# A change to a kernel

A Trainium2 kernel in raw Bass for eight cores. Each change is traced through the code before it is run; then its result is given, and at the end why.

## The inputs

The reference program's inputs, by name, type and shape, before any split over the cores:

~~~text
L0_attn_x: float32 [8, 256, 128]
L0_attn_Wq: float32 [16, 64, 128]
L0_attn_Wk: float32 [16, 64, 128]
L0_attn_Wv: float32 [16, 64, 128]
L0_attn_Wo: float32 [128, 1024]
L0_attn_bo: float32 [128]
L0_ffn_Wqkv: float32 [6, 128, 3072]
L0_ffn_q_scale: float32 [6, 64]
L0_ffn_k_scale: float32 [6, 64]
L0_ffn_Wo: float32 [6, 1024, 128]
L0_ffn_ln_g: float32 [6, 128]
L0_ffn_ln_b: float32 [6, 128]
L0_ffn_W1: float32 [6, 128, 682]
L0_ffn_b1: float32 [6, 682]
L0_ffn_W2: float32 [6, 341, 128]
L0_ffn_b2: float32 [6, 128]
L0_c: float32 [8, 128]
L0_wmod: float32 [128, 768]
L1_attn_Wq: float32 [128, 1024]
L1_attn_Wk: float32 [128, 1024]
L1_attn_Wv: float32 [128, 1024]
L1_attn_Wo: float32 [1024, 128]
L1_ffn_w_gate: float32 [352, 128]
L1_ffn_w_up: float32 [352, 128]
L1_ffn_w_down: float32 [128, 352]
L1_c: float32 [8, 128]
L1_wmod: float32 [128, 768]
~~~

## The kernel

This version passes the check below. Parts that the changes do not touch are left out, as marked.

~~~python
from contextlib import ExitStack
import numpy as np
import concourse.bass as bass
from concourse import mybir
ALU = mybir.AluOpType
ACT = mybir.ActivationFunctionType
AX = mybir.AxisListType
F32 = mybir.dt.float32
BF16 = mybir.dt.bfloat16
P = 128
NCORES = 8
S = 256
DH = 64
PAIRS = 8
INNER = PAIRS * P
# ... lines 16 to 22 left out
FIRST = 8
# ... lines 24 to 29 left out
HALF = S // 2
QUADS = PAIRS // 2
ITEMS = DEPTH * 2 * QUADS
QUARTER = DH // 4
ROTARY_ORDER = np.concatenate([np.arange(a, a + QUARTER) for a in (0, DH // 2, QUARTER, 3 * QUARTER)])
# ... lines 35 to 39 left out
        self.n += 1
        instruction.then_inc(self.sem, 1)
        self.e.wait_ge(self.sem, self.base + self.n)
def build(nc, xT, cT, wmod, bo, w0, w1, wl, f1, f2, cols, tabs, mask, mats, wgu, wd, out):
    ctx = ExitStack()
    with ctx:
        def sb(name, shape, dt=F32):
            return ctx.enter_context(nc.sbuf_tensor(name, shape, dt))
        def sem(name):
            return ctx.enter_context(nc.semaphore(name))
        X = sb("X", [P, S])
        R = sb("R", [P, S])
        H = sb("H", [P, S])
        WB = sb("WB", [P, 4 * INNER])
        WL = sb("WL", [P, 2, 4 * INNER])
        W1 = sb("W1", [P, 2, 2 * FI])
        W2 = sb("W2", [P, 2, 3, P])
        XS = sb("XS", [P, 2, 1 + S])
        RM = sb("RM", [P, 1 + S])
        CO = sb("CO", [P, DEPTH * NV])
        TAB = sb("TAB", [P, 4, S])
        LT = sb("LT", [P, 2, 4, S])
        MSK = sb("MSK", [P, 2, P])
        MSKB = sb("MSKB", [P, 2, 2 * P], BF16)
        MAT = sb("MAT", [P, 5, P])
        IDB = sb("IDB", [P, P], BF16)
        CT = sb("CT", [P, 2])
        CE = sb("CE", [P, 2])
        CR = sb("CR", [P, 2])
        MOD = sb("MOD", [P, 2, 6])
        MT = sb("MT", [P, 2, 2])
        BO = sb("BO", [P, 1])
        KC = sb("KC", [P, 4])
        xc = sb("xc", [P, S])
        xq = sb("xq", [P, S])
        WM = sb("WM", [P, 2, 6 * P])
        t1, rt, qk, sq = (sb(v, [P, 2, 4 * HALF]) for v in ("t1", "rt", "qk", "sq"))
        lpt = sb("lpt", [P, 2, 4 * DH])
        lk = sb("lk", [P, PAIRS, WIN + S])
        lv_ = sb("lv", [P, 2, 2, INNER])
        c2 = sb("c2", [P, HALF])
        rstd = sb("rstd", [P, HALF])
        xg = sb("xg", [P, HALF])
        hl = sb("hl", [P, HALF])
        hg = sb("hg", [P, 3, HALF])
        ga = sb("ga", [P, 3, HALF])
        rl = sb("rl", [P, 2, 260])
        rn = sb("rn", [P, 2, 260])
        qz = sb("qz", [P, PAIRS, 2, S])
        kT = sb("kT", [P, PAIRS, S])
        vb = sb("vb", [P, PAIRS, 2, P])
        mx = sb("mx", [P, 2, 16])
        bm = sb("bm", [P, 2, 16])
        LIM = sb("LIM", [P, 16])
        sm = sb("sm", [P, 2, 16])
        rq = sb("rq", [P, 4, 4])
        nb = sb("nb", [P, 2, 4])
        rs = sb("rs", [P, 2, 16])
        dl = sb("dl", [P, 2, 16])
        al = sb("al", [P, 2, 16])
        ls = sb("ls", [P, 2, 16])
        wt = sb("wt", [P, 2, 16])
        SH = sb("SH", [P, 6 * 1024])
        def share(at, *shape):
            names = "abcd"[:len(shape)]
            return SH[:, at:at + int(np.prod(shape))].rearrange(
                f"p ({' '.join(names)}) -> p {' '.join(names)}", **dict(zip(names, shape)))
        s1 = share(0, 2, 1024)
        pe_ = share(2048, 2, 1024)
        pn = share(4096, 2, 1024)
        pt = lv_[:, :, :, :].rearrange("p l j d -> p (l j d)")[:, 0:8 * S].rearrange(
            "p (a h k n) -> p a h k n", a=2, h=2, k=2)
        ot = sb("ot", [P, 2, S])
        WG = sb("WG", [P, 3, 2, P])
        WD = sb("WD", [P, QI])
        mag, sgn, low, high = t1, rt, sq, qk
        blk = sb("blk", [P, 2, 3, QI // BLOCK])
        tok = sb("tok", [P, S])
        diag, rows = hg[:, 0:2, :], ga[:, 0:2, :]
        dev = sb("dev", [P, 2])
        idle = sb("idle", [P, P], BF16)
        hid, act_ = (WL[:, 0, i * 2 * QI:(i + 1) * 2 * QI].rearrange("p (j n) -> p j n", j=2) for i in range(2))
        h3 = share(0, 3, S)
        hT = share(3 * S, S)
        WGT = share(4 * S, 2, QI)
        WDT = share(4 * S + 2 * QI, 3, P)
        PS = ctx.enter_context(nc.psum_tensor("PS", [P, 8, 512], F32))
        s_x = sem("s_x")
        s_mat = [sem("s_mat0"), sem("s_mat1")]
        s_ct = sem("s_ct")
        s_bo = sem("s_bo")
        s_wm = [sem("s_wm0"), sem("s_wm1")]
        s_co = sem("s_co")
        s_wb = [sem(f"s_wb{i}") for i in range(QUADS)]
        s_kc = sem("s_kc")
        s_wq = sem("s_wq")
        s_out = sem("s_out")
        s_early = sem("s_early")
# ... lines 138 to 184 left out
        g_qev = sem("g_qev")
        g_vev = sem("g_vev")
        g_sc = sem("g_sc")
        g_d = sem("g_d")
# ... lines 189 to 228 left out
        COUNTERS = [g_av, g_d, g_exp, g_mx, g_oev, g_pn, g_pta, g_ptv, g_qev, g_qk, g_res, g_sc, g_tp,
# ... lines 230 to 232 left out
        B_EARLY = 0, 4
        HALVES = slice(0, HALF), slice(HALF, S)
# ... lines 235 to 237 left out
        def ln_centre(e, call, ready, count, c=slice(0, S)):
            e.wait_ge(ready, count)
            e.matmul(PS[:, B_LN, c], CENTRE, X[:, c], start=True, stop=True).then_inc(n_cen, 1)
        def ln_variance(e, call, c=slice(0, S)):
            e.wait_ge(n_sq, call + 1)
            e.matmul(PS[:, B_LN, S + c.start:S + c.stop], MEAN, xq[:, c], start=True, stop=True).then_inc(n_var, 1)
        def ln_square(e, call, c=slice(0, S)):
            e.wait_ge(n_cen, call + 1)
            e.activation(xq[:, c], PS[:, B_LN, c], ACT.Square).then_inc(n_sq, 1)
        def ln_deviation(e, call, c=slice(0, S)):
# ... lines 248 to 251 left out
        def ln_apply(e, call, k, scale, offset, c=slice(0, S)):
# ... lines 253 to 259 left out
            else:
                for h in range(2):
                    r = slice(h * DH, (h + 1) * DH)
# ... lines 263 to 273 left out
        def rows_act(e):
            e.wait_ge(n_row, 1)
            e.activation(rows[:, :, :], PS[:, 7, 0:2 * P].rearrange("p (i n) -> p i n", i=2), ACT.Copy)
        def tokens_pe(e):
            e.wait_ge(g_res, FIRST + 2)
            for c in HALVES:
                i = e.matmul(PS[:, B_LN, c], X[:, c], CENTRE, start=True, stop=True)
            i.then_inc(n_cen, 1)
        def tokens_act(e):
            e.wait_ge(n_cen, 5)
            for j, c in enumerate(HALVES):
                i = e.activation(xq[:, c], PS[:, B_LN, c], ACT.Square, accum_out=dev[:, j:j + 1])
            i.then_inc(n_sq, 1)
            e.wait_ge(n_sq, 5)
            e.activation(dev[:, :], dev[:, :], ACT.Ln, bias=KC[:, 2:3], scale=1.0 / P).then_inc(n_ln, 1)
            e.wait_ge(n_ln, 5)
            e.activation(dev[:, :], dev[:, :], ACT.Exp, scale=-0.5).then_inc(n_rs, 1)
        def tokens_dve(e):
            e.wait_ge(n_rs, 5)
            for j, c in enumerate(HALVES):
                i = e.scalar_tensor_tensor(out=xc[:, c], in0=PS[:, B_LN, c], scalar=dev[:, j:j + 1], in1=rows[:, 0, :],
                                           op0=ALU.mult, op1=ALU.mult)
                i.then_inc(n_xn, 1)
            for j, c in enumerate(HALVES):
                e.wait_ge(n_xn, 5 + j)
                e.tensor_tensor(tok[:, c], xc[:, c], rows[:, 1, :], ALU.add).then_inc(n_h, 1)
        def mod_pe(e, k, columns, bank):
            for j in columns:
                i = e.matmul(PS[:, bank, j:j + 1], WM[:, k, j * P:(j + 1) * P], CE[:, k:k + 1],
                             start=True, stop=True)
            i.then_inc(s_m, 1)
        def mod_dve(e, chain, k, bank, a, b):
            chain(e.tensor_copy(MOD[:, k, a:b], PS[:, bank, a:b]))
            for j in range(a, b):
                g = MOD[:, k, j:j + 1]
                sg, ab = MT[:, 0:1, j // 3], MT[:, 1:2, j // 3]
                if j % 3 == 1:
                    chain(e.tensor_scalar(g, g, 1.0, None, ALU.add))
                if j % 3 == 2:
                    e.tensor_scalar(sg, g, 0.0, 2.0, ALU.is_ge, ALU.mult)
                    chain(e.scalar_tensor_tensor(out=ab, in0=g, scalar=-1.0, in1=g, op0=ALU.mult, op1=ALU.max))
                    e.tensor_scalar(sg, sg, -1.0, None, ALU.add)
                    chain(e.tensor_scalar(ab, ab, 0.25, None, ALU.max))
                    chain(e.tensor_tensor(g, sg, ab, ALU.mult))
        NS, LAST = PAIRS, 12
        HEADS = [(i // 2, slice(i % 2 * DH, (i % 2 + 1) * DH), slice(i * WIN, (i + 1) * WIN)) for i in range(4)]
        BY_VECTOR = 2
        OPS, BEHIND = 14, 8
        WEIGHTS_FROM, WEIGHTS_PER_STEP = 4, 2
        WEIGHTS_ABS, WEIGHTS_SIGN = (1, 7), (6, 13)
        ZEROED = 9
        def steps(e, base, stages, beside=None):
            for s in range(NS + LAST):
                for stage, lag in stages:
                    if 0 <= s - lag < NS:
                        stage(s - lag, base + s - lag)
                if beside is not None:
                    beside(s)
        def place(n):
            l, r = divmod(n, 2 * QUADS)
            return l, r // QUADS, r % QUADS
        def rounds(order, after=()):
            for r in range(2 * DEPTH + 4):
                for stage, times, offset in order:
                    n, count = times * r + offset, times * 2 * DEPTH
                    if stage in after:
                        n, count = n - count, times
                    if 0 <= n < count:
                        stage(n)
        B_NORM, B_SCORE, B_V, B_WO, B_FFN = 2, 4, 5, 6, 7
        B_VALUES = B_NORM, B_NORM + 1
        def local_pe(e):
            before = dict(values=0, norms=0, project_v=0, hidden=0)
            def project(n):
                l, j, g = place(n)
                if g == 0:
                    if j == 0:
                        e.wait_ge(s_wl[l % 2], 16 * (l // 2 + 1))
                    if n == 0:
                        e.wait_ge(n_h, 2)
                    if l:
                        e.wait_ge(f_out, 2 * (l - 1) + j + 1)
                if n >= 2:
                    e.wait_ge(s_t1, n - 1)
                x = XS[:, l % 2, j * HALF:(j + 1) * HALF]
                for i in range(4):
                    w = i // 2 * INNER + (2 * g + i % 2) * P
                    m = e.matmul(PS[:, n % 2, i * HALF:(i + 1) * HALF], WL[:, l % 2, w:w + P], x,
                                 start=True, stop=True)
                m.then_inc(s_qk, 1)
            def project_v(n):
                l, j, g = place(n)
                if g % 2 == 0:
                    v = n // 2
                    if v:
                        e.wait_ge(s_vev, v)
                    if before["hidden"]:
                        e.wait_ge(f_gu, 3 * before["hidden"])
                    before["project_v"] += 1
# ... lines 373 to 393 left out
            def scores(n):
# ... lines 395 to 399 left out
                e.matmul(PS[:, B_SCORE, 0:4 * DH], IDB[:, :], MSKB[:, j, :], start=True, stop=False,
                         skip_group_check=True)
                for u in range(4):
                    for c, r, q in HEADS:
                        a = j * HALF + u * WIN
                        i = e.matmul(PS[q, B_SCORE, u * DH:(u + 1) * DH],
# ... lines 406 to 409 left out
            def values(n):
# ... lines 411 to 418 left out
                blocks_ = [(j, b, b * DH + WIN, DH if b < 3 else WIN, b * WIN) for b in range(4)]
                if j:
                    blocks_.append((0, 3, 0, WIN, 0))
                for s, (k, b, a, w, o) in enumerate(blocks_):
                    d = b * 4 * DH + g * DH
                    for c, r, q in HEADS:
                        i = e.matmul(PS[r, B_VALUES[c], o:o + w], lv_[q, l % 2, k, d:d + DH], lpt[q, p, a:a + w],
# ... lines 426 to 479 left out
            def early(t):
# ... lines 481 to 488 left out
                e.matmul(PS[:, B_EARLY[t % 2], 0:HALF], WB[:, t * P:(t + 1) * P], H[:, c], start=True, stop=True)
                e.matmul(PS[:, B_EARLY[t % 2], HALF:2 * HALF], WB[:, INNER + t * P:INNER + (t + 1) * P], H[:, c],
                         start=True, stop=True)
                e.matmul(PS[:, B_EARLY[t % 2], 2 * HALF:3 * HALF], H[:, c],
# ... lines 493 to 503 left out
        def local_act(e):
# ... lines 505 to 510 left out
            def evac_v(n):
                l, j, g = place(n)
                if g % 2 == 0:
# ... lines 514 to 517 left out
                    e.activation(v[:, :, g // 2 * P:(g // 2 + 1) * P],
                                 PS[:, B_V, :].rearrange("p (b m) -> p b m", b=4), ACT.Copy).then_inc(s_vev, 1)
# ... lines 520 to 529 left out
            def exps(n, h):
                p = n % 2
                if h == 0:
                    e.wait_ge(s_nb, n + 1)
                    if n >= 2:
                        e.wait_ge(s_pn, n - 1)
                        e.wait_ge(s_rs, n - 1)
                for u in (2 * h, 2 * h + 1):
                    x = e.activation(pe_[:, p, u * DH:(u + 1) * DH], PS[:, B_SCORE, u * DH:(u + 1) * DH],
                                     ACT.Exp, bias=nb[:, p, u:u + 1], scale=rq[:, n % 4, u:u + 1],
                                     accum_out=sm[:, p, u:u + 1])
                if h:
                    x.then_inc(s_exp, 1)
            def exps_low(n):
                exps(n, 0)
            def exps_high(n):
                exps(n, 1)
            def evac(n):
                p = n % 2
                e.wait_ge(s_av, n + 1)
                if n >= 2:
                    e.wait_ge(s_wo, n - 1)
                a, b = B_VALUES
                e.activation(ot[:, p, :].rearrange("p (c n) -> p c n", c=2), PS[:, a:b + 1, 0:HALF],
                             ACT.Copy).then_inc(s_oev, 1)
            def spread(f):
                e.wait_ge(f_cen, f + 1)
                e.activation(c2[:, :], PS[:, B_FFN, 0:HALF], ACT.Square).then_inc(f_sq, 1)
            def deviation(f):
                e.wait_ge(f_var, f + 1)
                e.activation(rstd[:, :], PS[:, B_FFN, 0:HALF], ACT.Ln, bias=KC[:, 2:3]).then_inc(f_ln, 1)
                e.wait_ge(f_ln, f + 1)
                e.activation(rstd[:, :], rstd[:, :], ACT.Exp, scale=-0.5).then_inc(f_rs, 1)
            def gate_table(f):
                e.preload_act_table_set("gelu_and_others")
            def gates(f):
                l = f // 2
                e.wait_ge(f_gate, f + 1)
                if f:
                    e.wait_ge(f_gu, 3 * f)
                for i, (o, w) in enumerate(FCH):
                    b = l * NV + C_B1G + i
                    e.activation(ga[0:w, i, :], PS[0:w, B_FFN, i * HALF:(i + 1) * HALF], ACT.Gelu,
                                 bias=CO[0:w, b:b + 1]).then_inc(f_ge, 1)
                e.preload_act_table_set("natural_log_exp_and_others")
            def half_square(n):
                ln_square(e, 2, HALVES[0])
            def half_deviation(n):
                ln_deviation(e, 2, HALVES[0])
            def evac_early(t):
                e.wait_ge(s_early, t + 1)
                for h in range(2):
                    r = slice(h * DH, (h + 1) * DH)
                    e.activation(qz[r, t, h, 0:HALF], PS[r, B_EARLY[t % 2], 0:HALF], ACT.Copy)
                e.activation(kT[:, t, 0:HALF], PS[:, B_EARLY[t % 2], HALF:2 * HALF], ACT.Copy)
                e.activation(vb[:, t, 0, :], PS[:, B_EARLY[t % 2], 2 * HALF:3 * HALF], ACT.Copy).then_inc(s_eev, 1)
            def magnitudes(n):
                e.wait_ge(s_add, ITEMS)
                quant_act(e, 2 + n)
                quant_sign(e, 2 + n)
            rounds([
                (norms, 4, -1), (exps_high, 4, -2), (evac_v, 4, -1), (evac_early, 8, -2), (evac, 4, -3),
                (squares, 4, 0), (magnitudes, 2, 0), (exps_low, 4, -1), (norms, 4, 0), (half_square, 1, 0),
                (exps_high, 4, -1), (evac_early, 8, -1), (evac_v, 4, 0), (half_deviation, 1, 0), (evac, 4, -2),
                (evac_early, 8, 0), (squares, 4, 1), (exps_low, 4, 0), (norms, 4, 1), (exps_high, 4, 0),
                (evac_v, 4, 1), (evac, 4, -1), (evac_early, 8, 1), (magnitudes, 2, 1), (squares, 4, 2),
                (exps_low, 4, 1), (exps_high, 4, 1), (evac_early, 8, 2), (spread, 1, -1), (norms, 4, 2),
                (evac_early, 8, 3), (evac_v, 4, 2), (deviation, 1, -1), (gate_table, 1, -1), (squares, 4, 3),
                (evac, 4, 0), (evac_early, 8, 4), (gates, 1, -1), (exps_low, 4, 2), (evac_early, 8, 5)],
                (evac_early, magnitudes, half_square, half_deviation))
        def local_dve(e):
            def partners(n):
                p = n % 2
                e.wait_ge(s_qk, n + 1)
                if n >= 2:
                    e.wait_ge(s_add, n - 1)
                e.stream_shuffle(rt[:, p, :], PS[:, p, :], PARTNERS).then_inc(s_sh, 1)
            def rotary(n):
                l, j, g = place(n)
                p = n % 2
                e.wait_ge(s_sq, n + 1)
                if n % (2 * QUADS) == 0:
                    e.wait_ge(s_lt, 4 * (l + 1))
                table = LT[:, l % 2, 0:2, j * HALF:(j + 1) * HALF].unsqueeze(2).broadcast_to([P, 2, 2, HALF])
                e.tensor_tensor(t1[:, p, :].rearrange("p (i c n) -> p i c n", i=2, c=2),
                                PS[:, p, :].rearrange("p (i c n) -> p i c n", i=2, c=2), table,
                                ALU.mult).then_inc(s_t1, 1)
            def keys(n):
                l, j, g = place(n)
                p = n % 2
                e.wait_ge(s_rn, n + 1)
                if n >= 4:
                    e.wait_ge(s_exp, n - 3)
                e.tensor_scalar(rq[:, n % 4, :], rn[:, p, 2 * HALF:2 * HALF + 4], 1e12, None, ALU.min)
                e.wait_ge(s_add, n + 1)
                e.scalar_tensor_tensor(out=lk[:, 2 * g:2 * g + 2, WIN + j * HALF:WIN + (j + 1) * HALF],
                                       in0=rn[:, p, 0:2 * HALF].rearrange("p (c n) -> p c n", c=2), scalar=1e12,
                                       in1=qk[:, p, 2 * HALF:4 * HALF].rearrange("p (c n) -> p c n", c=2),
                                       op0=ALU.min, op1=ALU.mult).then_inc(s_kn, 1)
            def maxima(n):
                p = n % 2
                e.wait_ge(s_sc, n + 1)
                e.tensor_reduce(mx[:, p, 0:4], PS[:, B_SCORE, 0:4 * DH].rearrange("p (u k) -> p u k", u=4),
# ... lines 633 to 636 left out
            def sums(n):
# ... lines 638 to 642 left out
            def turn(n):
# ... lines 644 to 647 left out
                e.transpose(lpt[:, p, :], pn[:, p, 0:4 * DH]).then_inc(s_pt, 1)
            def middle(f):
# ... lines 650 to 653 left out
                for h in range(2):
                    r, a = slice(h * DH, (h + 1) * DH), j * HALF + h
                    i = e.tensor_tensor(RM[r, a:a + HALF], PS[r, B_WO, 0:HALF], XS[r, l % 2, a:a + HALF], ALU.add)
                i.then_inc(f_mid, 1)
            def gains(f):
                l = f // 2
                e.wait_ge(f_sq, f + 1)
                e.tensor_scalar(xg[:, :], PS[:, B_FFN, 0:HALF], CO[:, l * NV + C_G:l * NV + C_G + 1], None,
                                ALU.mult).then_inc(f_xg, 1)
            def normed(f):
                l = f // 2
                e.wait_ge(f_rs, f + 1)
                e.tensor_tensor(xg[:, :], xg[:, :], rstd[:, :], ALU.mult).then_inc(f_n, 1)
                e.wait_ge(f_n, f + 1)
                e.tensor_scalar(hl[:, :], xg[:, :], CO[:, l * NV + C_B:l * NV + C_B + 1], None,
                                ALU.add).then_inc(f_h, 1)
            def gated(f):
                l = f // 2
                e.wait_ge(f_a, f + 1)
                for i, (o, w) in enumerate(FCH):
                    b = l * NV + C_B1A + i
                    e.wait_ge(f_ge, 3 * f + i + 1)
                    if f:
                        e.wait_ge(f_y, f)
                    e.scalar_tensor_tensor(out=hg[0:w, i, :], in0=PS[0:w, B_V, i * HALF:(i + 1) * HALF],
                                           scalar=CO[0:w, b:b + 1], in1=ga[0:w, i, :],
                                           op0=ALU.add, op1=ALU.mult).then_inc(f_gu, 1)
            def finish(f):
                l, j = divmod(f, 2)
                e.wait_ge(f_y, f + 1)
                for h in range(2):
                    r, a = slice(h * DH, (h + 1) * DH), j * HALF + h
                    out = XS[r, (l + 1) % 2, a:a + HALF] if l + 1 < DEPTH else R[r, j * HALF:(j + 1) * HALF]
                    i = e.scalar_tensor_tensor(out=out, in0=PS[r, B_FFN, 0:HALF],
                                               scalar=CO[r, l * NV + C_B2:l * NV + C_B2 + 1],
                                               in1=RM[r, a:a + HALF], op0=ALU.add, op1=ALU.add)
                i.then_inc(f_out, 1)
            def join(n):
                e.wait_ge(f_out, 2 * DEPTH - 1 + n)
                c = HALVES[n]
                e.scalar_tensor_tensor(out=X[:, c], in0=R[:, c], scalar=MOD[:, 0, 5:6], in1=X[:, c],
                                       op0=ALU.mult, op1=ALU.add).then_inc(l_res, 1)
            def half_apply(n):
                ln_apply(e, 2, 1, 1, 0, HALVES[0])
            def quantize(n):
                if n == 0:
                    e.wait_ge(s_ssq, ITEMS)
                    e.wait_ge(s_sc, ITEMS)
                for o in range(4 * n, 4 * n + 4):
                    quant(e, 2 + o // OPS, o % OPS)
            rounds([
                (partners, 4, 0), (quantize, 7, -1), (sums, 4, -2), (join, 2, 0), (maxima, 4, -1), (rotary, 4, 0),
                (quantize, 7, 0), (turn, 4, -2), (keys, 4, 0), (sums, 4, -1),
                (partners, 4, 1), (half_apply, 1, 0), (maxima, 4, 0), (rotary, 4, 1), (turn, 4, -1),
                (keys, 4, 1), (sums, 4, 0), (partners, 4, 2), (maxima, 4, 1),
                (quantize, 7, 1), (quantize, 7, 2), (middle, 1, -1), (rotary, 4, 2), (turn, 4, 0),
                (quantize, 7, 3), (sums, 4, 1), (gains, 1, -1), (quantize, 7, 4), (keys, 4, 2),
                (partners, 4, 3), (normed, 1, -1), (maxima, 4, 2), (quantize, 7, 5), (rotary, 4, 3),
                (gated, 1, -1), (turn, 4, 1), (finish, 1, -1), (join, 2, 1), (keys, 4, 3)],
                (quantize, join, half_apply))
        def rotary_table(e, l, i):
            if l >= 2:
                e.wait_ge(s_t1, (l - 1) * 2 * QUADS)
            c = l * NV + (C_QS, C_KS, C_QSR, C_KSR)[i]
            e.tensor_scalar(LT[:, l % 2, i, :], TAB[:, i, :], CO[:, c:c + 1], None, ALU.mult).then_inc(s_lt, 1)
        def local_pool(e):
            def table(n):
                if n >= 4:
                    rotary_table(e, n // 4, n % 4)
            def rotated(n):
                l, j, g = place(n)
                p = n % 2
                if n % (2 * QUADS) == 0:
                    e.wait_ge(s_lt, 4 * (l + 1))
                e.wait_ge(s_sh, n + 1)
                table = LT[:, l % 2, 2:4, j * HALF:(j + 1) * HALF].unsqueeze(2).broadcast_to([P, 2, 2, HALF])
                x = rt[:, p, :].rearrange("p (i c n) -> p i c n", i=2, c=2)
                e.tensor_tensor(x, x, table, ALU.mult).then_inc(s_t2, 1)
            def add(n):
                p = n % 2
                e.wait_ge(s_t1, n + 1)
                e.wait_ge(s_t2, n + 1)
                if n >= 2:
                    e.wait_ge(s_sc, n - 1)
                e.tensor_tensor(qk[:, p, :], t1[:, p, :], rt[:, p, :], ALU.add).then_inc(s_add, 1)
            def divide(n):
                p = n % 2
                e.wait_ge(s_rs, n + 1)
                if n >= 2:
                    e.wait_ge(s_pt, n - 1)
                e.tensor_tensor(pn[:, p, 0:256].rearrange("p (g k) -> p g k", g=4),
                                pe_[:, p, 0:256].rearrange("p (g k) -> p g k", g=4),
                                rs[:, p, 0:4].unsqueeze(2).broadcast_to([P, 4, DH]), ALU.mult).then_inc(s_pn, 1)
            def signs(n):
                quant_pool(e, 2 + n)
            rounds([
                (rotated, 4, 0), (add, 4, 0), (table, 2, 4), (divide, 4, -1), (rotated, 4, 1), (add, 4, 1),
                (table, 2, 5), (signs, 2, 0), (divide, 4, 0), (rotated, 4, 2), (signs, 2, 1), (add, 4, 2),
                (divide, 4, 1), (rotated, 4, 3), (add, 4, 3), (divide, 4, 2)],
                (signs,))
        def score_bank(k, n, j):
            return 1 + (2 * n + j) % 3 if k else 2 + j
        def new_values(k):
            return PS[:, 0, S:S + P] if k else PS[:, 1, 0:S]
        def block_pe(e, k):
            new = slice(k * HALF, S)
            def project(t, n):
                if t == 0:
                    e.wait_ge(n_h, 3 * k + 1)
                    if k:
                        e.wait_ge(s_eev, PAIRS)
                if t % 2 == 0:
                    e.wait_ge(s_wb[t // 2], (k + 1) * 16)
                e.wait_ge(g_qev, FIRST + n)
                if k:
                    e.wait_ge(g_vev, FIRST + n)
                c = new
                e.matmul(PS[:, 0, c], WB[:, t * P:(t + 1) * P], H[:, c], start=True, stop=True)
                e.matmul(PS[:, 0, S + c.start:2 * S], WB[:, INNER + t * P:INNER + (t + 1) * P], H[:, c],
                         start=True, stop=True).then_inc(g_qk, 1)
            def project_v(t, n):
                if t == 0:
                    e.wait_ge(n_h, 3 * k + 1)
                if t % 2 == 0:
                    e.wait_ge(s_wb[t // 2], (k + 1) * 16)
                e.wait_ge(g_vev, FIRST + n)
                if k:
                    e.wait_ge(g_qev, FIRST + n)
                for j in range(k, 2):
                    i = e.matmul(new_values(k)[:, (j - k) * P:(j - k + 1) * P], H[:, j * P:(j + 1) * P],
                                 WB[:, 2 * INNER + t * P:2 * INNER + (t + 1) * P],
                                 start=True, stop=True)
                i.then_inc(g_vp, 1)
            def scores(t, n):
                p = t % 2
                if n == 0:
                    e.wait_ge(s_pz, ZEROED)
                e.wait_ge(g_qev, FIRST + n + 1)
                for j in range(2):
                    e.wait_ge(g_d, FIRST + 2 * n + j - 1 - k)
                    for h in range(2):
                        i = e.matmul(PS[:, score_bank(k, n, j), h * S:(h + 1) * S], qz[:, t, h, j * P:(j + 1) * P],
                                     kT[:, t, :], start=True, stop=True)
                    i.then_inc(g_sc, 1)
            def turn(t, n):
                p = t % 2
                e.wait_ge(g_pn, FIRST + n + 1)
                e.wait_ge(g_pta, FIRST + n)
                e.wait_ge(g_ptv, FIRST + n)
                for h in range(2):
                    for kt in range(2):
                        for j in range(2):
                            o = kt * S + j * P
                            c = (2 * j + h) * S + kt * P
                            i = e.transpose(PS[:, 4 + h, o:o + P], pn[:, p, c:c + P], IDN)
                i.then_inc(g_tp, 1)
            def values(t, n):
                p = t % 2
                e.wait_ge(g_pta, FIRST + n + 1)
                e.wait_ge(g_ptv, FIRST + n + 1)
                e.wait_ge(g_oev, FIRST + n)
                for h in range(2):
                    for kt in range(2):
                        i = e.matmul(PS[h * DH:(h + 1) * DH, 6, 0:S],
                                     vb[:, t, kt, h * DH:(h + 1) * DH], pt[:, p, h, kt, :],
                                     start=(kt == 0), stop=(kt == 1), skip_group_check=True)
                i.then_inc(g_av, 1)
            def project_out(t, n):
                p = t % 2
                e.wait_ge(g_oev, FIRST + n + 1)
                if t == 0:
                    e.wait_ge(g_res, FIRST + k)
                i = e.matmul(PS[:, 7, 0:S], WB[:, 3 * INNER + t * P:3 * INNER + (t + 1) * P],
                             ot[:, p, :], start=(t == 0), stop=(t == NS - 1))
                i.then_inc(g_wo, 1)
            def fill(s):
                if k == 0 and s == 8:
                    keep_warm(e, 0, 30)
            order = ([(scores, 1), (project, 0), (project_v, 0), (project_out, 6), (values, 4), (turn, 3)],
                     [(scores, 1), (project_v, 0), (project, 0), (project_out, 7), (values, 5), (turn, 4)])[k]
            steps(e, k * NS, order, fill)
        def block_act(e, k):
            new = slice(k * HALF, S)
            def evac_qk(t, n):
                e.wait_ge(g_qk, FIRST + n + 1)
                if k:
                    e.wait_ge(g_vp, FIRST + n + 1)
                    e.wait_ge(g_sc, FIRST + 2 * (n - PAIRS + 1))
                for h in range(2):
                    r = slice(h * DH, (h + 1) * DH)
                    e.activation(qz[r, t, h, new], PS[r, 0, new], ACT.Copy)
                e.activation(kT[:, t, new], PS[:, 0, S + new.start:2 * S], ACT.Copy).then_inc(g_qev, 1)
            def evac_v(t, n):
                e.wait_ge(g_vp, FIRST + n + 1)
                e.wait_ge(g_av, FIRST + n - 7)
                if k:
                    e.wait_ge(g_qk, FIRST + n + 1)
                e.activation(vb[:, t, k:, :], new_values(k).rearrange("p (j d) -> p j d", d=P),
                             ACT.Copy).then_inc(g_vev, 1)
            def exps(t, n):
                p = t % 2
                e.wait_ge(g_d if k else g_mx, FIRST + (2 * n + 2 if k else n + 1))
                e.wait_ge(g_pn, FIRST + n - 1)
                e.wait_ge(g_w, FIRST + n - 1)
                if k == 0:
                    for g in range(4):
                        i = e.activation(pe_[:, p, g * S:(g + 1) * S], s1[:, p, g * S:(g + 1) * S],
                                         ACT.Exp, bias=nb[:, p, g:g + 1], scale=SC0,
                                         accum_out=sm[:, p, g:g + 1])
                    i.then_inc(g_exp, 1)
                else:
                    a, d = (v[:, p, :].rearrange("p (g k) -> p g k", k=4)[:, :, 1:4] for v in (al, dl))
                    e.activation(a, d, ACT.Exp, scale=DH ** -0.5)
                    e.activation(pe_[:, p, :], s1[:, p, :], ACT.Exp,
                                 scale=DH ** -0.5).then_inc(g_exp, 1)
            def evac_pt(t, n):
                p = t % 2
                e.wait_ge(g_tp, FIRST + n + 1)
                e.wait_ge(g_av, FIRST + n - 1)
                e.activation(pt[:, p, 0, :, :].rearrange("p a n -> p (a n)"), PS[:, 4, :],
                             ACT.Copy).then_inc(g_pta, 1)
                if k and t < PAIRS - BY_VECTOR:
                    e.activation(pt[:, p, 1, :, :].rearrange("p a n -> p (a n)"), PS[:, 5, :],
                                 ACT.Copy).then_inc(g_ptv, 1)
            def evac_o(t, n):
                p = t % 2
                e.wait_ge(g_av, FIRST + n + 1)
                e.wait_ge(g_wo, FIRST + n - 1)
                e.activation(ot[:, p, :], PS[:, 6, 0:S], ACT.Copy).then_inc(g_oev, 1)
            def magnitudes(s):
                if s in WEIGHTS_ABS:
                    quant_act(e, WEIGHTS_ABS.index(s))
                    quant_sign(e, WEIGHTS_ABS.index(s))
            order = ([(evac_v, 1), (evac_pt, 4), (evac_qk, 0), (exps, 2), (evac_o, 4)],
                     [(evac_qk, 0), (evac_v, 0), (evac_o, 5), (evac_pt, 4), (exps, 1)])[k]
            steps(e, k * NS, order, magnitudes if k == 0 else None)
        def block_dve(e, k):
            SOFT, WGHT = (2, 2), (0, 2)
            before = k * NS
            def soft(t, n):
                p = t % 2
                chain = Chain(e, s_cs, before * SOFT[0] + (n - before) * SOFT[k])
                e.wait_ge(g_exp, FIRST + n - 1)
                if k == 0:
                    s1v = s1[:, p, :].rearrange("p (j n) -> p j n", j=2)
                    for j in range(2):
                        e.wait_ge(g_sc, FIRST + 2 * n + j + 1)
                        i = e.tensor_scalar(s1v[:, j, :], PS[:, 2 + j, :], 0.0, -1.0e9, ALU.is_equal, ALU.mult)
                    chain(i)
                    for j in range(2):
                        e.tensor_tensor(s1v[:, j, :], PS[:, 2 + j, :], s1v[:, j, :], ALU.add).then_inc(g_d, 1)
                    e.wait_ge(g_d, FIRST + 2 * n + 2)
                    chain(e.tensor_reduce(mx[:, p, 0:4], s1[:, p, :].rearrange("p (g q) -> p g q", g=4),
                                          AX.X, ALU.max))
                    e.tensor_scalar(nb[:, p, :], mx[:, p, 0:4], -SC0, None, ALU.mult).then_inc(g_mx, 1)
                else:
                    for j in range(2):
                        e.wait_ge(g_sc, FIRST + 2 * n + j + 1)
                        i = e.tensor_reduce(bm[:, p, 8 * j:8 * j + 8],
                                            PS[:, score_bank(k, n, j), :].rearrange("p (g q) -> p g q", g=8),
                                            AX.X, ALU.max)
                    chain(i)
                    chain(e.tensor_tensor_scan(mx[:, p, :], LIM[:, :], bm[:, p, :], 0.0, ALU.min, ALU.max))
# ... lines 917 to 919 left out
                    for j in range(2):
                        e.tensor_tensor(
                            s1[:, p, j * 512:(j + 1) * 512].rearrange("p (g q) -> p g q", g=8),
                            PS[:, score_bank(k, n, j), :].rearrange("p (g q) -> p g q", g=8),
                            mx[:, p, 8 * j:8 * j + 8].rearrange("p (g o) -> p g o", o=1)
                            .broadcast_to([P, 8, 64]), ALU.subtract).then_inc(g_d, 1)
                assert chain.n == SOFT[k]
            def weights(t, n):
# ... lines 928 to 933 left out
                chain = Chain(e, s_cw, (n - before) * WGHT[k])
                chain(e.tensor_reduce(sm[:, p, :], pe_[:, p, :].rearrange("p (g q) -> p g q", g=16),
                                      AX.X, ALU.add))
                chain(e.tensor_tensor_scan(ls[:, p, :], al[:, p, :], sm[:, p, :], 0.0, ALU.mult, ALU.add))
                e.reciprocal(wt[:, p, :], ls[:, p, :]).then_inc(g_w, 1)
                assert chain.n == WGHT[k], chain.n
            def evac_pt(t, n):
                p = t % 2
                if k and t < PAIRS - BY_VECTOR:
# ... lines 943 to 947 left out
            def divide(t, n):
                if t >= PAIRS - BY_VECTOR:
# ... lines 950 to 960 left out
            def quantize(s):
# ... lines 962 to 966 left out
            steps(e, k * NS, order, quantize if k == 0 else None)
        def block_pool(e, k):
            before = k * NS
            def divide(t, n):
# ... lines 971 to 976 left out
                else:
                    chain = Chain(e, s_cp, (n - before) * 3)
                    w, a, u = (v[:, p, :].rearrange("p (g k) -> p g k", k=4) for v in (wt, al, rs))
                    chain(e.tensor_tensor(u[:, :, 0:3], w[:, :, 0:3], a[:, :, 1:4], ALU.mult))
                    for i in (2, 1, 0):
                        j = e.tensor_tensor(w[:, :, i:i + 1], u[:, :, i:i + 1], w[:, :, i + 1:i + 2], ALU.mult)
                        if i:
                            chain(j)
# ... lines 985 to 988 left out
                if k and t >= PAIRS - BY_VECTOR:
# ... lines 990 to 1092 left out
        def fp4_act(e):
# ... lines 1094 to 1100 left out
            e.activation(WGT[:, :, :], PS[:, 4:6, 0:QI], ACT.Copy).then_inc(q_wt, 1)
            e.wait_ge(q_t, 2)
            e.activation(WDT[:, 0:2, :], PS[:, 6, 0:2 * P].rearrange("p (i n) -> p i n", i=2), ACT.Copy)
            w = QCH[2][1]
            e.activation(WDT[0:w, 2, :], PS[0:w, 6, 2 * P:3 * P], ACT.Copy).then_inc(q_wt, 1)
            for j, c in enumerate(HALVES):
                e.wait_ge(q_t, 3 + j)
                e.activation(hT[:, c], PS[:, 7, c], ACT.Copy).then_inc(q_wt, 1)
# ... lines 1109 to 1114 left out
            for j in range(2):
                e.wait_ge(q_t, 5 + j)
                e.activation(h3[:, 0:2, j * P:(j + 1) * P], PS[:, j, 0:2 * P].rearrange("p (i n) -> p i n", i=2),
                             ACT.Copy)
                e.activation(h3[0:w, 2, j * P:(j + 1) * P], PS[0:w, j, 2 * P:3 * P], ACT.Copy).then_inc(q_ev, 1)
# ... lines 1120 to 1193 left out
            e.wait_ge(s_mat[0], 16)
            ln_centre(e, 0, s_x, 16)
            keep_warm(e, 0, 7)
            ln_variance(e, 0)
            e.wait_ge(s_wm[0], 16)
            e.wait_ge(s_m, 1)
            mod_pe(e, 0, (0, 1), 2)
            mod_pe(e, 0, (2, 3, 4, 5), 7)
            e.wait_ge(s_mat[1], 16)
            block_pe(e, 0)
            keep_warm(e, 0, 12)
            ln_centre(e, 1, g_res, FIRST + 1)
            keep_warm(e, 0, 12)
            ln_variance(e, 1)
            e.wait_ge(s_wm[1], 16)
            mod_pe(e, 1, range(6), 7)
            keep_warm(e, 0, 22)
            local_pe(e)
            keep_warm(e, 5, 20)
            ln_centre(e, 3, l_res, 2, HALVES[1])
            keep_warm(e, 5, 8)
            ln_variance(e, 3, HALVES[1])
            rows_pe(e)
            keep_warm(e, 5, 20)
            block_pe(e, 1)
            tokens_pe(e)
            fp4_pe(e)
        @block.scalar
        def _(e):
            e.preload_act_table_set("natural_log_exp_and_others")
            e.wait_ge(s_ct, 16)
            e.activation(CE[:, :], CT[:, :], ACT.Exp, scale=-1.0).then_inc(s_c, 1)
            e.wait_ge(s_kc, 1)
            ln_square(e, 0)
            ln_deviation(e, 0)
            block_act(e, 0)
            ln_square(e, 1)
            ln_deviation(e, 1)
            local_act(e)
            ln_square(e, 3, HALVES[1])
            ln_deviation(e, 3, HALVES[1])
            rows_act(e)
            block_act(e, 1)
            tokens_act(e)
            fp4_act(e)
        @block.gpsimd
        def _(e):
            chain = Chain(e, s_pz, 0)
            for r in (slice(0, DH), slice(DH, P)):
                chain(e.memset(qz[r, :, 1 - r.start // DH, :], 0.0))
            chain(e.memset(lk[:, :, 0:WIN], 0.0))
            chain(e.memset(XS[DH:P, :, 0:1], 0.0))
            chain(e.memset(RM[DH:P, 0:1], 0.0))
            chain(e.memset(al[:, :, :], 0.0))
            chain(e.memset(LIM[:, :], BIG))
            chain(e.memset(LIM[:, 0:16:4], -BIG))
            chain(e.memset(WG[QCH[2][1]:P, 2, :, :], 0.0))
            assert chain.n == ZEROED
            e.wait_ge(s_co, 16 * 3)
            for i in range(4):
                rotary_table(e, 0, i)
            block_pool(e, 0)
            local_pool(e)
            block_pool(e, 1)
            fp4_pool(e)
        @block.vector
        def _(e):
            e.memset(idle[:, :], 0.0).then_inc(s_idle, 1)
            for i, v in enumerate((NFLOOR, NBIAS, LN_EPS)):
                x = e.memset(KC[:, i:i + 1], v)
            x.then_inc(s_kc, 1)
            chain = Chain(e, s_v, 0)
            e.wait_ge(s_c, 1)
            chain(e.tensor_scalar(CE[:, :], CE[:, :], 1.0, None, ALU.add))
            chain(e.reciprocal(CR[:, :], CE[:, :]))
            e.tensor_tensor(CE[:, :], CT[:, :], CR[:, :], ALU.mult).then_inc(s_m, 1)
            e.wait_ge(s_m, 2)
            mod_dve(e, chain, 0, 2, 0, 2)
            ln_apply(e, 0, 0, 1, 0)
            e.wait_ge(s_m, 3)
            mod_dve(e, chain, 0, 7, 2, 6)
            e.wait_ge(s_bo, 16)
            chain(e.tensor_tensor(BO[:, :], BO[:, :], MOD[:, 0, 2:3], ALU.mult))
            chain(e.tensor_scalar(X[:, :], X[:, :], BO[:, :], None, ALU.add))
            block_dve(e, 0)
            ln_apply(e, 1, 0, 4, 3)
            for j in range(2):
                chain(e.tensor_copy(MSKB[:, j, :].rearrange("p (u k) -> p u k", u=4),
                                    MSK[:, 1:2, 0:DH].broadcast_to([P, 4, DH])))
            chain(e.memset(MSKB[:, 0, 0:WIN], MASKED))
            e.tensor_copy(IDB[:, :], IDN)
            e.wait_ge(s_m, 4)
            mod_dve(e, chain, 1, 7, 0, 6)
            local_dve(e)
            rows_dve(e)
            ln_apply(e, 3, 1, 1, 0, HALVES[1])
            block_dve(e, 1)
            tokens_dve(e)
            fp4_dve(e)
def _tables():
    half = np.arange(0, DH, 2, dtype=np.float32)
    inv = (np.float32(1.0) / np.float32(10000.0) ** (half / np.float32(DH))).astype(np.float32)
    tok = np.arange(S, dtype=np.float32)
    freq = np.concatenate([tok[:, None] * inv[None, :]] * 2, -1)
    base = ((half + np.float32(0.4 * DH)) / np.float32(1.4 * DH)).astype(np.float32)
# ... lines 1299 to 1301 left out
    sign = np.where(np.arange(DH) < DH // 2, -1.0, 1.0).astype(np.float32)
# ... lines 1303 to 1312 left out
def _mats():
    ones = np.kron(np.eye(2), np.ones((DH, DH)))
    mean = np.full((P, P), 1.0 / P)
    heads = np.tile(ones[:, ::DH], (1, DH))
    return np.stack([mean, np.eye(P) - mean, ones, np.eye(P), heads], 1).astype(np.float32)
def kernel(**inputs):
# ... lines 1319 to 1326 left out
    qk = a["L0_ffn_Wqkv"][:, :, :2 * INNER].reshape(DEPTH, P, 2 * INNER // DH, DH)[..., ROTARY_ORDER]
# ... lines 1328 to 1334 left out
    for c, n in ((C_QS, "q_scale"), (C_KS, "k_scale")):
        v = a["L0_ffn_" + n].T
        cols[:, :, c] = np.concatenate([v[ROTARY_ORDER]] * 2)
        partner = np.concatenate([v[DH // 2:], v[:DH // 2]])
# ... lines 1339 to 1357 left out
~~~

## The check

Each version is built for the chip and then run in the instruction-level simulator with its race detector on. The run must end, and the outputs must be finite and agree with the reference within bounds. A version can fail by a data race, a semaphore race, a deadlock, NaN or inf, wrong values, a read of memory that it has not written, or a refusal by the build. The simulator fills memory that was never written with NaN and refuses most reads of bytes that still belong to an earlier tile. The race detector takes semaphore waits and drains, with what follows from them, as order. Queue order serves between TensorE's matmuls and transposes, except in the row-tile case below; on another engine it does not order a compute instruction's write after an earlier compute instruction's read, whatever the distance. It also counts as data races, when nothing orders them, two engines on one PSUM bank and 32-partition quadrant, reads included; two matmuls from different row tiles of one tiling mode into one bank and quadrant; and two Pool instructions in which different Q7 cores both read or both write the same 16 partitions, the cores being counted from each operand's start partition. A wait on an engine's compute instruction covers its earlier compute instructions. Most reads of SBUF or PSUM bytes last written under another tensor's name are refused, padding included.

## Change 1, to the kernel above

~~~diff
--- before.py
+++ after.py
@@ -707,7 +707,7 @@
                 (partners, 4, 1), (half_apply, 1, 0), (maxima, 4, 0), (rotary, 4, 1), (turn, 4, -1),
                 (keys, 4, 1), (sums, 4, 0), (partners, 4, 2), (maxima, 4, 1),
                 (quantize, 7, 1), (quantize, 7, 2), (middle, 1, -1), (rotary, 4, 2), (turn, 4, 0),
-                (quantize, 7, 3), (sums, 4, 1), (gains, 1, -1), (quantize, 7, 4), (keys, 4, 2),
+                (quantize, 7, 3), (sums, 4, 1), (quantize, 7, 4), (keys, 4, 2),
                 (partners, 4, 3), (normed, 1, -1), (maxima, 4, 2), (quantize, 7, 5), (rotary, 4, 3),
                 (gated, 1, -1), (turn, 4, 1), (finish, 1, -1), (join, 2, 1), (keys, 4, 3)],
                 (quantize, join, half_apply))
~~~

### Trace

1. The diff has one hunk, in the `rounds([...])` list of `local_dve`. It drops the tuple `(gains, 1, -1)` between `(sums, 4, 1)` and `(quantize, 7, 4)`. The function `gains` stays defined but is never called. Touched: buffer `xg` (its writer), PSUM bank `B_FFN` = 7 (one Vector read), `f_sq` (one Vector wait), `f_xg` (its increment), and the column `C_G` of `CO`.

2. What was called before. `rounds` computes `n = times * r + offset` with `times` 1 and `offset` -1, so `gains(f)` ran with f = r - 1: none at r = 0, f = 0 at r = 1, f = 1 at r = 2, and the last f = 2*DEPTH - 1 at r = 2*DEPTH. After the change it runs for no f. Each call did `e.wait_ge(f_sq, f + 1)`, then `e.tensor_scalar(xg[:, :], PS[:, B_FFN, 0:HALF], CO[...], None, ALU.mult).then_inc(f_xg, 1)`. `gains` is in no `after` tuple, and the other stages' n depend only on r, so their indices do not move.

3. Does another printed line write `xg` or increment `f_xg`? The only other write is in `normed`: `e.tensor_tensor(xg[:, :], xg[:, :], rstd[:, :], ALU.mult).then_inc(f_n, 1)`, which reads `xg` too. No printed line other than `gains` increments `f_xg`. So `f_xg` stays at 0, and if `normed(0)` is reached it reads 128 columns nobody wrote.

4. Is `normed(0)` reached? It waits `f_rs >= 1`. `f_rs` comes from `deviation(0)` on ScalarE, which first waits `f_var >= 1` and then `f_ln >= 1`. `f_var` belongs to the TensorE variance stage of `local_pe`, whose body is among the omitted lines. The question is what that stage waits for.

5. Constraints on that stage from printed lines. `spread(f)` reads `PS[:, B_FFN, 0:HALF]` after `f_cen`, the centred values, and `deviation(f)` reads the same `PS[:, B_FFN, 0:HALF]` after `f_var`, now the variance. Thus TensorE overwrites bank 7 columns 0:128 between the two. In the passing version `gains(f)` also reads those columns as centred values, so the variance matmul must come after Vector's read. The Trainium skill's PSUM page says two engines on one bank and quadrant at once collide, and the check counts unordered ones as a race. A wait on `f_sq` covers only ScalarE's read; Vector's needs a Vector signal.

6. Could that signal be something else than `f_xg`? The next Vector increments after `gains` are those of `quantize(4)`, `keys(2)` and `partners(3)`, before `normed`. For f = 2*DEPTH - 1, at r = 2*DEPTH, `keys` with n = 4r + 2 is past 8*DEPTH - 1, and so is `partners`; `quantize` with n = 7r + 4 is past 7. No Vector stage between `gains` and `normed` runs in that round, except `maxima(4r + 2)`, which is out of range too. The only Vector increment between the last `gains` and `normed` is therefore `f_xg`.

7. A second reading agrees. In the passing version `normed` reads `xg` on the same engine as its writer with only `f_rs` waited on. The Trainium skill's Vector page says the drain does not make such a read safe without a semaphore. `f_rs` orders it only if the chain `f_rs`, `f_ln`, `f_var` runs back to a wait on `f_xg`. Its exact line is omitted; its presence follows for the last f from step 6, and the stage takes f as its index like every other, so a count of f + 1 is implied.

8. Trip f = 0 after the change. `middle(0)` still increments `f_mid`, centring runs, and `spread(0)` gives `f_sq` = 1. The variance step needs `f_xg >= 1` and holds at 0. TensorE stops in queue order, `f_var` stays 0, ScalarE stops in `deviation(0)`, and Vector stops in `normed(0)` at `f_rs >= 1`. Pool then starves on `s_t1`. No instruction can raise `f_xg`.

9. Does anything fail earlier? The unwritten `xg` is read only past `f_rs`, so it is masked by the stop. Vector's removed read of bank 7 creates no new conflict. The other Vector stages near the hole, `sums(1)` and `quantize(4)`, use neither `xg` nor `B_FFN` in their printed parts.

10. Weighing: certain on every schedule is the stall at the first variance step of the local part. Were the wait on `f_xg` absent at f = 0, a fault would still remain: the read of unwritten `xg` in `normed(0)`. The forecast is a hang, with TensorE waiting on `f_xg`.

Verdict before the run: it deadlocks (chance of passing: 1 in 100).

### Result

The version deadlocked.

~~~text
DeadlockException: Deadlock detected!
simulate(): machine quiescent with 17 timeline(s) still parked — deadlock:
  Core 0: PE is stuck at I-986 (Matmult, kernel.py:448): f_xg (Sem154) is 0 and must be >= 1. Nothing found on this core adds to it.
  Core 0: SP is stuck at I-102 (DMACopy, kernel.py:1156): s_wo (Sem141) is 4 and must be >= 8. PE I-1065 (Matmult, kernel.py:436) would add 1, but comes 71 instructions after I-986, where
~~~

## Trying a fix

Steps 5 to 8 of the trace found this fault: PE at I-986 (kernel.py:448) wants `f_xg` at 1 and it stays 0, as nothing adds to it. The SP wait, `s_wo` 4 against 8, follows from it, since I-1065 is queued behind I-986; that line is cut. A repair can fill `xg` and raise `f_xg` before the variance. `spread` already reads the same columns, so it can do both and Vector's round stays without the stage.

~~~diff
--- before.py
+++ after.py
@@ -556,4 +556,6 @@
                 e.wait_ge(f_cen, f + 1)
                 e.activation(c2[:, :], PS[:, B_FFN, 0:HALF], ACT.Square).then_inc(f_sq, 1)
+                g = f // 2 * NV + C_G
+                e.activation(xg[:, :], PS[:, B_FFN, 0:HALF], ACT.Copy, scale=CO[:, g:g + 1]).then_inc(f_xg, 1)
             def deviation(f):
                 e.wait_ge(f_var, f + 1)
@@ -656,9 +658,4 @@
                     i = e.tensor_tensor(RM[r, a:a + HALF], PS[r, B_WO, 0:HALF], XS[r, l % 2, a:a + HALF], ALU.add)
                 i.then_inc(f_mid, 1)
-            def gains(f):
-                l = f // 2
-                e.wait_ge(f_sq, f + 1)
-                e.tensor_scalar(xg[:, :], PS[:, B_FFN, 0:HALF], CO[:, l * NV + C_G:l * NV + C_G + 1], None,
-                                ALU.mult).then_inc(f_xg, 1)
             def normed(f):
                 l = f // 2
~~~

`spread(f)` now raises `f_xg` to f + 1 before PE's variance may overwrite bank 7. `normed(f)` waits on `f_rs`, a later ScalarE increment, so it sees `xg`. Rewriting `xg` follows Vector's read for f - 1, likely through `f_h`, then `f_gate`, which `gates(f - 1)` awaits. No new wait can block. The risks are that last, partly unprinted chain, and whether a copy takes a per-partition scale; both look small. Chance of passing: 86 in 100.

The patched version passed the check.

The run confirms that one ScalarE stage can supply both `xg` and `f_xg`; it was not run on a chip. The patch cures the fault and adds no wait. It keeps `gains` out of Vector's round and gives ScalarE one more instruction, ahead of `norms` in that round. That `f_gate` orders the rewrite of `xg` was a guess at left-out lines; the detector found no race, but the run does not show which chain orders it. The cause rests on "Steps 5 to 8", yet step 6 is partly false.

## Why change 1 failed

The deciding rule comes from the code's `wait_ge`: a wait whose count nothing raises never ends. Before the change, `gains(f)`, for each f from 0 to 2*DEPTH - 1, gave the signal, after its own read of the columns and its write of `xg`. The left-out line is likely the variance product that `deviation` awaits through `f_var`.

A chip would hang too (not run): the debugging page of the Trainium skill lists unsatisfiable semaphore waits as a cause of hangs. Deleting the wait instead would still leave `xg` unwritten for `normed`.

The trace in hindsight. Steps 3, 5 and 8 decided it; the message settles the unseen wait that step 7 inferred, and that it asks for 1.

Step 6 is false: "`quantize` with n = 7r + 4 is past 7". `quantize` is in `after`, so at r = 2*DEPTH the count 14*DEPTH is subtracted, n is 4 and it runs between `gains` and `normed`. The same step counts `maxima` between them, yet it follows `normed`. Its "`keys(2)` and `partners(3)`" are 6 and 7 beside `gains(0)`.

Step 7's "follows for the last f from step 6" loses that support, and its "only if" is too strict: a wait on a later Vector increment would also order the read. From steps 5 and 7 the left-out wait on `f_xg` was only likely. Step 9's "`sums(1)` and `quantize(4)`" are, at r = 1, `sums(5)` and no `quantize`.

Step 8's stopping places for ScalarE, Vector and Pool are unproved: `norms(6)` and `evac_v(6)`, whose waits are left out, come before `deviation(0)`, and `partners(7)`, needing `s_qk` 8, comes before `normed(0)`.

To carry over. When a stage is dropped from a schedule list, list each semaphore that it increments and each buffer that it fills, then find who still waits for those counts or reads those bytes. Where the list has an `after` group, apply its subtraction before calling a stage out of range.
